# A change to a kernel

A Trainium2 kernel in raw Bass. Each change is traced through the code before it is run; then its result is given, and at the end why.

## The inputs

From the reference program:

~~~python
kernel_name = 'mk_recurrent_d2_jaxref_r8_1ca995'
~~~

The reference program's inputs, by name, type and shape:

~~~text
L0_attn_x: float32 [16, 256, 128]
L0_attn_W: float32 [128, 128]
L0_attn_b: float32 [128]
L0_ffn_shared_gate: float32 [256, 128]
L0_ffn_shared_up: float32 [256, 128]
L0_ffn_shared_down: float32 [128, 256]
L0_ffn_gate_w: float32 [8, 128, 256]
L0_ffn_up_w: float32 [8, 128, 256]
L0_ffn_down_w: float32 [8, 256, 128]
L0_ffn_router_w: float32 [8, 128]
L0_ffn_routing_bias: float32 [8]
L1_attn_Wqkv: float32 [128, 128]
L1_attn_temp: float32 [16, 1]
L1_attn_Wout: float32 [128, 128]
L1_attn_bout: float32 [128]
L1_ffn_Wp1: float32 [128, 128]
L1_ffn_bp1: float32 [128]
L1_ffn_Wp2: float32 [128, 8]
L1_ffn_bp2: float32 [8]
L1_ffn_W1: float32 [8, 128, 256]
L1_ffn_b1: float32 [8, 256]
L1_ffn_W2: float32 [8, 256, 128]
L1_ffn_b2: float32 [8, 128]
L1_ffn_Wo: float32 [128, 128]
L1_ffn_bo: float32 [128]
~~~

## The kernel

This version passes the check below. Parts that the changes do not touch are left out, as marked.

~~~python
from contextlib import ExitStack
import numpy as np
import concourse.bass as bass
from concourse import mybir
F32 = mybir.dt.float32
BF16 = mybir.dt.bfloat16
I32 = mybir.dt.int32
U32 = mybir.dt.uint32
ALU = mybir.AluOpType
ACT = mybir.ActivationFunctionType
AX = mybir.AxisListType.X
NB = 16
NT = 32
NE = 8
NU = 71
NG = 18
ROW = 130
NOWHERE = 1 << 20
EPS = 1e-5
CW, _c = {}, 0
for _n, _w in [("ident", 128), ("dist", 512), ("upper", 128), ("e8", 256), ("unit", 72), ("head", 16)]:
    CW[_n] = (_c, _c + _w)
    _c += _w
CK = _c
# ... lines 25 to 28 left out
AK = _c
# ... lines 30 to 34 left out
DK = _c
EK = 516
class Line:
    def __init__(self, sem):
        self.sem, self.count, self.steps, self.past = sem, 0, [], {}
    def wait(self, *toks):
        for t in toks:
            if t is None:
                continue
            if isinstance(t, list):
                self.wait(*t)
                continue
            sem, v = t
            if self.past.get(sem.name, 0) < v:
                self.past[sem.name] = v
                self.steps.append(lambda e, s=sem, n=v: e.wait_ge(s, n))
    def do(self, fn, *toks):
        self.wait(*toks)
        self.steps.append(fn)
    def tell(self, fn, *toks):
        self.wait(*toks)
        self.count += 1
        self.steps.append(lambda e, f=fn: f(e).then_inc(self.sem, 1))
        return (self.sem, self.count)
    def dma(self, fn, box, *toks):
        self.wait(*toks)
        box[1] += 16
        self.steps.append(lambda e, f=fn, s=box[0]: f(e).then_inc(s, 16))
        return (box[0], box[1])
    def run(self, e):
        for s in self.steps:
            s(e)
def mm(out, lhsT, rhs, start=True, stop=True):
    return lambda e: e.matmul(out, lhsT, rhs, start=start, stop=stop)
def tr(out, in_, ident):
    return lambda e: e.transpose(out, in_, ident)
def act(out, in_, func, bias=0.0, scale=1.0, accum=None):
    if accum is None:
        return lambda e: e.activation(out, in_, func, bias=bias, scale=scale)
    return lambda e: e.activation(out, in_, func, bias=bias, scale=scale, accum_out=accum)
def cp(out, in_):
    return lambda e: e.tensor_copy(out, in_)
def tt(out, a, b, op):
    return lambda e: e.tensor_tensor(out, a, b, op)
def ts(out, a, s1, s2=None, op0=ALU.mult, op1=None):
    if op1 is None:
        return lambda e: e.tensor_scalar(out, a, s1, None, op0)
    return lambda e: e.tensor_scalar(out, a, s1, s2, op0, op1)
def stt(out, a, s, b, op0, op1):
    return lambda e: e.scalar_tensor_tensor(out=out, in0=a, scalar=s, in1=b, op0=op0, op1=op1)
def ttr(out, a, b, op0, op1, init, accum):
    return lambda e: e.tensor_tensor_reduce(out, a, b, 1.0, init, op0, op1, accum)
def red(out, a, op, negate=False):
    if negate:
        return lambda e: e.tensor_reduce(out, a, AX, op, negate=True)
    return lambda e: e.tensor_reduce(out, a, AX, op)
def rcp(out, a):
    return lambda e: e.reciprocal(out, a)
def scan(out, a, b):
    return lambda e: e.tensor_tensor_scan(out, a, b, 0.0, ALU.mult, ALU.add)
def bc(ap, shape):
    return ap.unsqueeze(len(shape) - 1).broadcast_to(shape)
def program(nc, D, out):
    with ExitStack() as ctx:
        def sb(name, shape, dt=F32):
            return ctx.enter_context(nc.sbuf_tensor(name, shape, dt))
        def sem(name):
            return ctx.enter_context(nc.semaphore(name))
        X = sb("X", [128, NT, 128])
        XA = sb("XA", [128, NT, ROW])
        XB = sb("XB", [128, NT, ROW])
        XT = sb("XT", [128, NT * 128])
        FT = sb("FT", [128, NT * 128])
        F = sb("F", [128, NT, 128])
        S = sb("S", [128, NT, 128])
        SH = sb("SH", [128, NT, 128])
        C = sb("C", [128, CK])
        WA = sb("WA", [128, AK])
        WB = sb("WB", [128, 768])
        WE = sb("WE", [128, NE * 768])
        WD = sb("WD", [128, DK])
        DI = sb("DI", [128, 64], I32)
        E = sb("E", [128, 2, 2, 256])
        PR = sb("PR", [128, 2, 2, 256])
        PT = sb("PT", [128, 2, 2, 256])
        ST = sb("ST", [128, NT, 6])
        MV = sb("MV", [128, NT, 2])
        RS = sb("RS", [128, NT])
        NM = sb("NM", [128, NT])
        SU = sb("SU", [128, NT])
        EPSB = sb("EPSB", [128, 1])
        BFC = sb("BFC", [128, 3, 256], BF16)
        RW = sb("RW", [128, 12, 32])
        POS = sb("POS", [128, 2, NT], I32)
        NI = sb("NI", [128, 2, 8], I32)
        EU = sb("EU", [128, 72])
        EUI = sb("EUI", [128, 72], I32)
        ONE = sb("ONE", [128, 256])
        ZB = sb("ZB", [128, ROW])
        XS = sb("XS", [128, 4, 4, ROW])
        XG = sb("XG", [128, 2, 512])
        HT = sb("HT", [128, 3, 256])
        YS = sb("YS", [128, 8, 128])
        SG = FT[:, 0:1536].rearrange("p (a b) -> p a b", a=3)
        HH = FT[:, 1536:3072].rearrange("p (a b) -> p a b", a=3)
# ... lines 140 to 143 left out
        WS = xs_flat[:, 0:4 * EK].rearrange("p (a b) -> p a b", a=4)
        UC = xg_flat[:, 0:504].rearrange("p (u e) -> p u e", e=7)
        JK = xg_flat.rearrange("p (a b) -> p a b", a=4)
        PXP = YS[:, :, :].rearrange("p (a b) d -> p a b d", a=2)
        WE2 = WE[:, 0:4096]
        YC = XB_flat[:, 0:8 * 512].rearrange("p (b q d) -> p b q d", b=8, q=4)
        OT = WE[:, 4096:5120].rearrange("p (a b) -> p a b", a=2)
        LG = WE[:, 5120:5632].rearrange("p (c i h) -> p c i h", c=8, i=4)
        HB = WE[:, 5632:5888].rearrange("p (b h) -> p b h", h=16)
        MX = WE[:, 5888:5952].rearrange("p (c m) -> p c m", c=8)
        SM = sb("SM", [128, 8, 32])
        A1 = sb("A1", [128, 16])
        SEL = sb("SEL", [16, 6, 8])
        SELI = sb("SELI", [16, 8], U32)
        BO3 = sb("BO3", [128, 128])
        PS = [ctx.enter_context(nc.psum_tensor(f"PS{i}", [128, 512], F32)) for i in range(8)]
        xs = nc.dram_tensor("xs_scratch", [NG * 4 * 128, ROW], F32, kind="Internal").ap()
        yc = nc.dram_tensor("yc_scratch", [NB * 128 * 4, 128], F32, kind="Internal").ap()
        def c_(n):
            return C[:, CW[n][0]:CW[n][1]]
        def a_(n):
            return WA[:, AW[n][0]:AW[n][1]]
        def d_(n):
            return WD[:, DW[n][0]:DW[n][1]]
        ident = c_("ident")
        pe, dve, sc, po, sp = (Line(sem(n)) for n in ("pe", "dve", "act", "pool", "sp"))
        box = {}
        def dsem(name):
            if name not in box:
                box[name] = [sem("d_" + name), 0]
            return box[name]
        def load(dst, src, name, *toks):
            return sp.dma(lambda e: e.dma_start(dst, src), dsem(name), *toks)
        def tile(T, t, n=1):
            return T[:, t * 128:(t + n) * 128]
        free = [None] * 8
        x_in = []
        def load_x(c):
            for b in (2 * c, 2 * c + 1):
                tok = load(X[:, 2 * b:2 * b + 2, :].rearrange("p i d -> p (i d)"),
                           D["x"][b].rearrange("(p i) d -> p (i d)", i=2), f"x{c}")
            x_in.append(tok)
        load_x(0)
        l_id = load(C[:, 0:128], D["consts"][:, 0:128], "id")
        l_wa = load(WA[:, :], D["wa"], "wa")
        load_x(1)
        for c in range(2, 8):
            load_x(c)
        l_c = load(C[:, 128:CK], D["consts"][:, 128:CK], "c")
        l_di = load(DI[:, :], D["dest"], "di")
        z1 = po.tell(lambda e: e.memset(ZB[:, :], 0.0))
        z2 = po.tell(lambda e: e.memset(ZB[:, 128:129].bitcast(I32), NOWHERE), z1)
        l_fill = load(xs.rearrange("(u p) r -> p u r", p=128), ZB[:, :].unsqueeze(1).broadcast_to([128, NG * 4, ROW]),
                      "fill", z2, x_in)
        l_wb = load(WB[:, :], D["wb"], "wb")
        l_we = load(WE[:, :], D["we"], "we")
        l_wd = load(WD[:, :], D["wd"], "wd")
        k_eps = po.tell(lambda e: e.memset(EPSB[:, :], EPS))
        k_one = po.tell(lambda e: e.memset(ONE[:, :], 1.0))
        k_bf1 = po.tell(lambda e: e.memset(BFC[:, 1, :], 1.0))
        def stats(T, t0, n, *toks):
            def one(t):
                return lambda e: e.bn_stats(ST[:, t, :], T[:, t, :])
            def two_(t):
                return lambda e: e.bn_aggr(MV[:, t, :], ST[:, t, :])
            a = [dve.tell(one(t), *toks) for t in range(t0, t0 + n)]
            return [dve.tell(two_(t), a[t - t0]) for t in range(t0, t0 + n)][-1]
        xt_done, xa_done, xb_done, sd_done = [], [], [], []
        def spread_in(c):
            t0 = 4 * c
            mv = stats(X, t0, 4, x_in[c])
            sd_done.append(sc.tell(act(RS[:, t0:t0 + 4], MV[:, t0:t0 + 4, 1], ACT.Sqrt, bias=EPSB[:, :]), mv, k_eps))
        def norm_in(c):
            t0 = 4 * c
            rs = dve.tell(rcp(RS[:, t0:t0 + 4], RS[:, t0:t0 + 4]), sd_done[c])
            for t in range(t0, t0 + 4):
                xa = dve.tell(ts(XA[:, t, 0:128], X[:, t, :], MV[:, t, 0:1], RS[:, t:t + 1], ALU.subtract, ALU.mult), rs)
            xa_done.append(xa)
        def turn_in(c):
            k = c % 2
            for j in range(4):
                tok = pe.tell(tr(PS[k][:, j * 128:(j + 1) * 128], XA[:, 4 * c + j, 0:128], ident), xa_done[c], l_id, free[k])
            free[k] = sc.tell(act(tile(XT, 4 * c, 4), PS[k][:, :], ACT.Copy), tok)
            xt_done.append(free[k])
        ft_done, f_done = [], []
        def logits(c):
            for t in range(4 * c, 4 * c + 4):
                tok = pe.tell(mm(PS[2][:, 8 * t:8 * t + 8], tile(XT, t), a_("router")), xt_done[c], l_wa)
            return tok
        def project(c):
            k = 3 + c % 2
            ft = pe.tell(mm(PS[k][:, :], a_("w0"), tile(XT, 4 * c, 4)), free[k])
            free[k] = sc.tell(act(tile(FT, 4 * c, 4), PS[k][:, :], ACT.Identity, bias=a_("b0")), ft, l_wa)
            ft_done.append(free[k])
        def turn_f(c):
            k = 5 + c % 2
            for j in range(4):
                tok = pe.tell(tr(PS[k][:, j * 128:(j + 1) * 128], tile(FT, 4 * c + j), ident), ft_done[c], free[k])
            free[k] = sc.tell(act(F[:, 4 * c:4 * c + 4, :], PS[k][:, :].rearrange("p (t d) -> p t d", d=128), ACT.Copy), tok)
            f_done.append(free[k])
        EARLY = 4
# ... lines 245 to 260 left out
        def et(ap):
            return ap.rearrange("p (e t) -> p e t", e=NE)
        def te(ap):
            return ap.rearrange("p (e t) -> p t e", e=NE)
        def over_e(ap):
            return ap.unsqueeze(1).broadcast_to([128, NE, NT])
        lgs, prob, eq, cand, oh1, oh2, ex, pos = (R8[:, i, :] for i in range(8))
        m1, m2, i1, i2, rw, w1, w2 = (RW[:, i, :] for i in range(7))
# ... lines 269 to 273 left out
        free[2] = q
# ... lines 275 to 282 left out
        def top(p, m, i, oh, tok):
            tok = dve.tell(red(m, te(p), ALU.max), tok)
            tok = dve.tell(tt(et(eq), et(p), over_e(m), ALU.is_equal), tok)
            tok = dve.tell(tt(cand, eq, c_("e8"), ALU.mult), tok)
            tok = dve.tell(red(i, te(cand), ALU.min), tok)
            return dve.tell(tt(et(oh), et(c_("e8")), over_e(i), ALU.is_equal), tok)
# ... lines 289 to 308 left out
        free[7] = dve.tell(tt(pos, within, ex, ALU.add), q)
# ... lines 310 to 319 left out
        def scatter(dst, idx, src, name, bound, *toks):
            return po.dma(lambda e: e.indirect_dma_start(
                out=dst, out_offset=bass.IndirectOffsetOnAxis(ap=idx, axis=0), in_=src, in_offset=None,
                bounds_check=bound, oob_is_err=False), dsem(name), *toks)
# ... lines 324 to 347 left out
        def turn_p(b):
            k, kb = 3 + b % 2, b % 2
            for j in range(2):
                for i in range(2):
                    tok = pe.tell(tr(PS[k][:, j * 256 + i * 128:j * 256 + (i + 1) * 128],
                                     PR[:, kb, i, j * 128:(j + 1) * 128], ident), ex_done[b], free[k])
            pt_done[b] = tok
            free[k] = dve.tell(cp(PT[:, kb, :, :], PS[k][:, :].rearrange("p (j i) -> p j i", j=2)), tok, pv_read.get(b - 2))
# ... lines 356 to 376 left out
        def up(j):
            c, f = divmod(j, 2)
            k = 2 * (j % 2)
            g = pe.tell(mm(PS[k][:, :], WB[:, f * 128:(f + 1) * 128], tile(XT, 4 * c, 4)), l_wb, free[k])
            u = pe.tell(mm(PS[k + 1][:, :], WB[:, 256 + f * 128:256 + (f + 1) * 128], tile(XT, 4 * c, 4)), free[k + 1])
            free[k] = sc.tell(act(SG[:, j % 3, :], PS[k][:, :], ACT.Silu), g, sg_read.get(j - 3), sc_done[NB - 1],
                              sg_read.get(("e", NU - 1)))
            free[k + 1] = dve.tell(tt(HH[:, j % 3, :], SG[:, j % 3, :], PS[k + 1][:, :], ALU.mult), u, free[k],
                                   h_read.get(j - 3), ehr.get(NU - 1))
            sg_read[j] = h_done[j] = free[k + 1]
        def down(c):
            k = 4 + c % 2
            for t in range(4):
                for f in range(2):
                    tok = pe.tell(mm(PS[k][:, t * 128:(t + 1) * 128], HH[:, (2 * c + f) % 3, t * 128:(t + 1) * 128],
                                     WB[:, 512 + f * 128:512 + (f + 1) * 128], start=f == 0, stop=f == 1),
                                  h_done[2 * c + 1], free[k])
            h_read[2 * c] = h_read[2 * c + 1] = tok
            free[k] = sc.tell(act(SH[:, 4 * c:4 * c + 4, :], PS[k][:, :].rearrange("p (t d) -> p t d", d=128), ACT.Copy), tok)
            return free[k]
        def shared(c0, c1):
            for j in range(2 * c0, 2 * c1):
                up(j)
                if j % 2 == 0 and j > 2 * c0:
                    down(j // 2 - 1)
            return down(c1 - 1)
        LATE = 5
        shared(0, LATE)
        JL = 2 * LATE - 1
# ... lines 406 to 409 left out
        def fetch(g):
            n = nu[g]
            xs_in[g] = load(XS[:, g % 4, 0:n, :], xs[g * 512:g * 512 + n * 128, :].rearrange("(u p) r -> p u r", p=128),
                            f"xs{g % 4}", dispatched, xs_read.get(g - 4), y_out.get(4 * (g - 4) + 3))
        def turn_x(g):
            for j in range(nu[g]):
                tok = pe.tell(tr(PS[6][:, j * 128:(j + 1) * 128], XS[:, g % 4, j, 0:128], ident), xs_in[g], free[6])
            xs_read[g] = tok
            free[6] = sc.tell(act(XG[:, g % 2, 0:nu[g] * 128], PS[6][:, 0:nu[g] * 128], ACT.Copy), tok, xg_read.get(g - 2))
            xg_done[g] = free[6]
        reg = {}
        def pick(u):
            def f(e):
                reg[u] = e.value_load(EUI[0:1, u:u + 1], min_val=0, max_val=7 * 768)
            pe.do(f, experts, l_we)
        def gate_up(u):
            g, j = divmod(u, 4)
            k = u % 3
            pick(u)
            tok = pe.tell(lambda e: e.matmul(PS[k][:, :], XG[:, g % 2, j * 128:(j + 1) * 128], WE[:, bass.ds(reg[u], 512)],
                                             start=True, stop=True), xg_done[g], free[k])
            if j == nu[g] - 1:
                xg_read[g] = tok
            a = sc.tell(act(SG[:, u % 3, 0:256], PS[k][:, 0:256], ACT.Silu), tok, sg_read.get(("e", u - 3)), sg_read[JL])
            free[k] = dve.tell(tt(HH[:, u % 3, 0:256], SG[:, u % 3, 0:256], PS[k][:, 256:512], ALU.mult), a,
                               ehr.get(u - 3), h_read[JL])
            sg_read[("e", u)] = eh_done[u] = free[k]
        def turn_h(u):
            k = 3 + u % 2
            for f in range(2):
                tok = pe.tell(tr(PS[k][:, f * 128:(f + 1) * 128], HH[:, u % 3, f * 128:(f + 1) * 128], ident),
                              eh_done[u], free[k])
            ehr[u] = tok
            free[k] = dve.tell(cp(HT[:, u % 3, :], PS[k][:, 0:256]), tok, ht_read.get(u - 3))
            ht_done[u] = free[k]
        def down_e(u):
            g, j = divmod(u, 4)
            k = (5, 7)[u % 2]
            for f in range(2):
                tok = pe.tell(lambda e, f=f: e.matmul(PS[k][:, 0:128], HT[:, u % 3, f * 128:(f + 1) * 128],
                                                      WE[:, bass.ds(reg[u] + (512 + f * 128), 128)],
                                                      start=f == 0, stop=f == 1), ht_done[u], free[k])
            ht_read[u] = tok
            free[k] = sc.tell(act(YS[:, u % 8, :], PS[k][:, 0:128], ACT.Copy, scale=XS[:, g % 4, j, 129:130]), tok,
                              y_out.get(u - 8))
            ys_done[u] = free[k]
            y_out[u] = scatter(yc, XS[:, g % 4, j, 128:129].bitcast(U32), YS[:, u % 8, :], f"y{u % 8}", NB * 128 * 4 - 1,
                               ys_done[u])
        for g in range(3):
            fetch(g)
        turn_x(0)
        for u in range(NU + 3):
            if u < NU:
                gate_up(u)
                if u % 4 == 2 and u // 4 + 1 < NG:
                    turn_x(u // 4 + 1)
                if u % 4 == 3 and u // 4 + 3 < NG:
                    fetch(u // 4 + 3)
            if 2 <= u < NU + 2:
                turn_h(u - 2)
            if u >= 3:
                down_e(u - 3)
        routed = [y_out[u] for u in range(NU - 8, NU)]
        sh_done = shared(LATE, 8)
        NC = 8
        WT, W2, XNB = FT, WE2, SH
        yin, yt_read = {}, {}
        x1_mid, xn_done, xt1_done = {}, {}, {}
        bo3 = dve.tell(ts(BO3[:, :], d_("bo"), 0.3), l_wd)
        def four(T, c):
            return T[:, 4 * c:4 * c + 4, 0:128]
        def collect(c):
            for b in (2 * c, 2 * c + 1):
                yin[c] = load(YC[:, b % 8, :, :].rearrange("p q d -> p (q d)"),
                              yc.rearrange("(b p q) d -> b p (q d)", b=NB, q=4)[b], f"yt{b % 8 // 2}",
                              routed, yt_read.get(c - 4), dispatched)
        def end0(c):
            y = YC[:, 2 * (c % 4):2 * (c % 4) + 2, :, :].rearrange("p b (i s) d -> p b i s d", s=2)
            F4 = four(F, c).rearrange("p (b i) d -> p b i d", b=2)
            e = po if c % 2 else dve
            a = e.tell(tt(F4, y[:, :, :, 0, :], y[:, :, :, 1, :], ALU.add), yin[c], pv_read[NB - 1])
            yt_read[c] = a
            return a
        def gate0(c, a):
            t = dve.tell(tt(four(SH, c), four(SH, c), four(F, c), ALU.add), a, sh_done)
            return sc.tell(act(four(F, c), four(SH, c), ACT.Silu), t)
        def rest0(c):
            m = po.tell(tt(four(F, c), four(F, c), four(S, c), ALU.mult), gated[c], s_done[NB - 1])
            x1 = po.tell(tt(four(X, c), four(X, c), four(F, c), ALU.add), m)
            mv = stats(X, 4 * c, 4, x1)
            t = slice(4 * c, 4 * c + 4)
            rooted[c] = sc.tell(act(RS[:, t], MV[:, t, 1], ACT.Sqrt, bias=EPSB[:, :]), mv)
        def norm1(c):
            r = slice(4 * c, 4 * c + 4)
            rs = dve.tell(rcp(RS[:, r], RS[:, r]), rooted[c])
            for t in range(4 * c, 4 * c + 4):
                xn_done[c] = dve.tell(ts(XA[:, t, 0:128], X[:, t, :], MV[:, t, 0:1], RS[:, t:t + 1], ALU.subtract,
                                         ALU.mult), rs)
        def turn1(c):
            k = c % 2
            for i in range(4):
                tok = pe.tell(tr(PS[k][:, i * 128:(i + 1) * 128], XA[:, 4 * c + i, 0:128], ident), xn_done[c], free[k])
            free[k] = sc.tell(act(tile(XT, 4 * c, 4), PS[k][:, :], ACT.Copy), tok)
            xt1_done[c] = free[k]
        N2, RN, DOT, SPI = (SM[:, i, 0:16] for i in range(4))
        HM = SM[:, 4, 0:16]
        hm = dve.tell(tt(HM, c_("head"), d_("temp"), ALU.mult), l_wd, l_c)
        w_done, hb_done, lg_done, px_done, px_read, ot_done, ot_read, s1_done, w2_read = ({} for _ in range(9))
        heads_in, heads_out, n2_done, heads_ps = {}, {}, {}, {}
        def w2v(b):
            return W2[:, b * 256:(b + 1) * 256]
        def proj(c):
            k = 2 + c % 2
            tok = pe.tell(mm(PS[k][:, :], d_("qkv"), tile(XT, 4 * c, 4)), xt1_done[c], l_wd, free[k])
            for h in range(2):
                b = 2 * c + h
                n2 = sc.tell(act(w2v(b), PS[k][:, h * 256:(h + 1) * 256], ACT.Square, accum=N2[:, b:b + 1]),
                             tok, routed)
            free[k] = sc.tell(act(tile(WT, 4 * c, 4), PS[k][:, :], ACT.Copy), routed, h_read[15])
            w_done[c] = free[k]
            n2_done[c] = n2
        def weigh(c):
            bb, n2 = slice(2 * c, 2 * c + 2), n2_done[c]
            r = dve.tell(ts(RN[:, bb], N2[:, bb], 1e-24, None, ALU.max), n2)
            r = dve.tell(rcp(RN[:, bb], RN[:, bb]), r)
            hb_done[c] = dve.tell(tt(HB[:, bb, :], HM.unsqueeze(1).broadcast_to([128, 2, 16]),
                                     bc(RN[:, bb], [128, 2, 16]), ALU.mult), r, hm)
        def heads(c):
            k = 4 + c % 2
            for i in range(4):
                b = 2 * c + i // 2
                tok = pe.tell(mm(PS[k][:, i * 16:(i + 1) * 16], w2v(b)[:, i % 2 * 128:(i % 2 + 1) * 128], HB[:, b, :]),
                              hb_done[c], free[k])
            heads_ps[c] = tok
        def center(c):
            k = 4 + c % 2
            lg = PS[k][:, 0:64].rearrange("p (i h) -> p i h", i=4)
            m = dve.tell(red(MX[:, c, 0:4], lg, ALU.max), heads_ps[c])
            free[k] = dve.tell(tt(LG[:, c, :, :], lg, bc(MX[:, c, 0:4], [128, 4, 16]), ALU.subtract), m)
            heads_in[c] = free[k]
        def soft(c):
            heads_out[c] = sc.tell(act(LG[:, c, :, :], LG[:, c, :, :], ACT.Exp), heads_in[c])
        def share(c):
            m = dve.tell(red(MX[:, c, 4:8], LG[:, c, :, :], ALU.add), heads_out[c])
            m = dve.tell(rcp(MX[:, c, 4:8], MX[:, c, 4:8]), m)
            px_done[c] = dve.tell(tt(PXP[:, c % 2, :, :].rearrange("p i (h d) -> p i h d", d=8),
                                     bc(LG[:, c, :, :], [128, 4, 16, 8]),
                                     MX[:, c, 4:8].unsqueeze(2).unsqueeze(3).broadcast_to([128, 4, 16, 8]), ALU.mult),
                                  m, px_read.get(c - 2))
        def spread(c):
            k, ks = c % 2, 6
            for i in range(4):
                tok = pe.tell(tr(PS[k][:, i * 128:(i + 1) * 128], PXP[:, c % 2, i, :], ident), px_done[c], free[k])
            for i in range(4):
                t2 = pe.tell(mm(PS[ks][:, i // 2:i // 2 + 1], PXP[:, c % 2, i, :], ONE[:, 0:1], start=i % 2 == 0,
                                stop=i % 2 == 1), free[ks])
            px_read[c] = t2
            bb = slice(2 * c, 2 * c + 2)
            q = dve.tell(ts(SPI[:, bb], PS[ks][:, 0:2], 1e-8, None, ALU.add), t2)
            free[ks] = q
            d = []
            for h in range(2):
                b = 2 * c + h
                d.append(dve.tell(ttr(JK[:, b % 4, :], PS[k][:, h * 256:(h + 1) * 256], w2v(b), ALU.mult, ALU.add, 0.0,
                                      DOT[:, b:b + 1]), tok))
            q = dve.tell(rcp(SPI[:, bb], SPI[:, bb]), q)
            q = dve.tell(tt(DOT[:, bb], DOT[:, bb], SPI[:, bb], ALU.mult), q, d)
            q = dve.tell(ts(DOT[:, bb], DOT[:, bb], 1.0, None, ALU.add), q)
            q = dve.tell(rcp(DOT[:, bb], DOT[:, bb]), q)
            for h in range(2):
                b = 2 * c + h
                free[k] = dve.tell(stt(OT[:, c % 2, h * 256:(h + 1) * 256], PS[k][:, h * 256:(h + 1) * 256],
                                       DOT[:, b:b + 1], tile(WT, 2 * b, 2), ALU.mult, ALU.mult),
                                   q, w_done[c], ot_read.get(c - 2))
            ot_done[c] = free[k]
        def out1(c):
            k = 7
            for i in range(4):
                tok = pe.tell(mm(PS[k][:, i * 128:(i + 1) * 128], OT[:, c % 2, i * 128:(i + 1) * 128], d_("wout")),
                              ot_done[c], free[k])
            ot_read[c] = tok
            free[k] = dve.tell(tt(four(S, c), d_("bout").unsqueeze(1).broadcast_to([128, 4, 128]),
                                  PS[k][:, :].rearrange("p (i d) -> p i d", d=128), ALU.subtract), tok)
            s1_done[c] = free[k]
        for c in range(4):
            collect(c)
        gated, rooted, halves_in = {}, {}, {}
        for c in range(NC + 1):
            if c < NC:
                halves_in[c] = end0(c)
                if c + 4 < NC:
                    collect(c + 4)
            if c:
                gated[c - 1] = gate0(c - 1, halves_in[c - 1])
        for i in range(NC + 1):
            if i < NC:
                rest0(i)
            if 1 <= i:
                norm1(i - 1)
            if 3 <= i:
                weigh(i - 3)
            if 4 <= i:
                center(i - 4)
            if 1 <= i:
                turn1(i - 1)
            if 2 <= i:
                proj(i - 2)
            if 3 <= i:
                heads(i - 3)
        tok = pe.tell(mm(PS[7][:, 0:16], d_("wp1"), XT[:, 255::256]), l_wd, [xt1_done[c] for c in range(NC)], free[7])
        a1 = sc.tell(act(A1[:, :], PS[7][:, 0:16], ACT.Gelu, bias=d_("bp1")), tok)
        proj(7)
        weigh(6)
        heads(6)
        center(5)
        tok = pe.tell(mm(PS[7][0:16, 0:8], A1[:, :], d_("wp2")), a1)
        lt = SEL[:, 0, :]
        tok = dve.tell(tt(lt, PS[7][0:16, 0:8], d_("bp2")[0:16, :], ALU.add), tok)
        free[7] = tok
        tok = dve.tell(red(SEL[:, 1, 0:1], lt, ALU.max, negate=True), tok)
        tok = sc.tell(act(SEL[:, 2, :], lt, ACT.Exp, bias=SEL[:, 1, 0:1], accum=SEL[:, 3, 0:1]), tok)
        early = 6
        for c in range(early):
            soft(c)
        weigh(7)
        center(6)
        heads(7)
        tok = dve.tell(rcp(SEL[:, 3, 0:1], SEL[:, 3, 0:1]), tok)
        tok = dve.tell(ts(SEL[:, 2, :], SEL[:, 2, :], SEL[:, 3, 0:1]), tok)
        tok = dve.tell(lambda e: e.max(SEL[:, 4, :], SEL[:, 2, :]), tok)
        chosen = dve.tell(lambda e: e.max_index(SELI[:, :], SEL[:, 4, :], SEL[:, 2, :]), tok)
        ws_in, ws_read = {}, {}
        def expert1(b):
            s = b % 4
            def f(e):
                v = e.value_load(SELI[b:b + 1, 0:1], min_val=0, max_val=7)
                return e.dma_start(WS[:, s, :], D["w1"][bass.ds(v, 1)].rearrange("o p k -> p (o k)"))
            ws_in[b] = sp.dma(f, dsem(f"ws{s}"), chosen, routed, ws_read.get(b - 4))
        for b in range(4):
            expert1(b)
        H1 = E
        RT = PT
        xnb_done, h1_done, h1_read, rt_done, rt_read, t_done = {}, {}, {}, {}, {}, {}
        for c in range(NC):
            xnb_done[c] = po.tell(tt(four(XNB, c), four(XA, c), BO3[:, :].unsqueeze(1).broadcast_to([128, 4, 128]), ALU.add),
                                  xn_done[c], bo3)
        def ff_up(b):
            k, s = 2 + b % 2, b % 4
            for f in range(2):
                tok = pe.tell(mm(PS[k][:, f * 256:(f + 1) * 256], WS[:, s, f * 128:(f + 1) * 128], tile(XT, 2 * b, 2)),
                              ws_in[b], free[k])
            for f in range(2):
                free[k] = sc.tell(act(H1[:, b % 2, f, :], PS[k][:, f * 256:(f + 1) * 256], ACT.Gelu,
                                      bias=WS[:, s, 512 + f:513 + f]), tok, h1_read.get(b - 2))
            h1_done[b] = free[k]
        def ff_down(b):
            k, s = 4, b % 4
            for f in range(2):
                tok = pe.tell(mm(PS[k][:, 0:256], WS[:, s, 256 + f * 128:256 + (f + 1) * 128], H1[:, b % 2, f, :],
                                 start=f == 0, stop=f == 1), h1_done[b], free[k])
            h1_read[b] = tok
            free[k] = sc.tell(act(RT[:, b % 2, 0, :], PS[k][:, 0:256], ACT.Identity, bias=WS[:, s, 514:515]), tok,
                              rt_read.get(b - 2))
            rt_done[b] = ws_read[b] = free[k]
            if b + 4 < NB:
                expert1(b + 4)
        def ff_out(b):
            k, h, c = 5, b % 2, b // 2
            for i in range(2):
                tok = pe.tell(mm(PS[k][:, (2 * h + i) * 128:(2 * h + i + 1) * 128], RT[:, b % 2, 0, i * 128:(i + 1) * 128],
                                 d_("wo")), rt_done[b], free[k])
            rt_read[b] = tok
            if h == 1:
                free[k] = dve.tell(stt(four(XNB, c), PS[k][:, :].rearrange("p (i d) -> p i d", i=4), 0.3,
                                       four(XNB, c), ALU.mult, ALU.add), tok, xnb_done[c])
                t_done[c] = free[k]
        stored = []
        def end1(c, last):
            g = sc.tell(act(four(F, c), four(XNB, c), ACT.Silu), t_done[c])
            e = dve if last else po
            m = e.tell(tt(four(F, c), four(F, c), four(S, c), ALU.mult), g, s1_done[c])
            a = e.tell(tt(four(X, c), four(X, c), four(F, c), ALU.add), m)
            for b in (2 * c, 2 * c + 1):
                stored.append(load(out[b].rearrange("(p i) d -> p (i d)", i=2),
                                   X[:, 2 * b:2 * b + 2, :].rearrange("p i d -> p (i d)"), "out", a))
        share(0)
        share(1)
        center(7)
        for c in range(early, NC):
            soft(c)
        for b in range(NB + 3):
            if b % 2 == 0 and b < NB:
                c = b // 2
                spread(c)
                if c + 2 < NC:
                    share(c + 2)
            if b < NB:
                ff_up(b)
            if b % 2 == 1 and b < NB:
                out1(b // 2)
            if 1 <= b < NB + 1:
                ff_down(b - 1)
            if 2 <= b < NB + 2:
                ff_out(b - 2)
                if b - 2 == 11:
                    for c in range(5):
                        end1(c, False)
        for c in range(5, NC):
            end1(c, c != 5)
        sp.wait(stored[-1], dispatched, l_fill, [y_out[u] for u in range(NU)])
        block = ctx.enter_context(nc.Block())
        @block.sync
        def _(e):
            sp.run(e)
        @block.tensor
        def _(e):
            pe.run(e)
        @block.vector
        def _(e):
            dve.run(e)
        @block.scalar
        def _(e):
            sc.run(e)
        @block.gpsimd
        def _(e):
            po.run(e)
# ... lines 736 to 738 left out
    def put(name, a):
        c[:, CW[name][0]:CW[name][1]] = a
# ... lines 741 to 751 left out
def layout(a):
    def rep(v):
        return np.broadcast_to(v.reshape(1, -1), (128, v.size))
    def halves(m):
        return np.concatenate([m[0:128], m[128:256]], axis=1)
# ... lines 757 to 763 left out
    wd = np.concatenate([a["L1_attn_Wqkv"].T, a["L1_attn_Wout"].T, a["L1_ffn_Wp1"], a["L1_ffn_Wp2"],
                         a["L1_ffn_bp1"].reshape(128, 1), rep(a["L1_ffn_bp2"]), rep(temp), rep(a["L1_attn_bout"]),
                         a["L1_ffn_Wo"], rep(a["L1_ffn_bo"])], axis=1)
    w1 = np.stack([np.concatenate([a["L1_ffn_W1"][e], halves(a["L1_ffn_W2"][e]), a["L1_ffn_b1"][e].reshape(2, 128).T,
                                   a["L1_ffn_b2"][e].reshape(128, 1), np.zeros((128, 1), np.float32)], axis=1)
                   for e in range(8)])
    return {"x": a["L0_attn_x"], "consts": consts, "dest": dest, "wa": wa, "wb": wb, "we": we, "wd": wd, "w1": w1}
def kernel(**inputs):
    import concourse.bacc as bacc
    from concourse.bass_utils import run_bass_kernel_spmd as run
    nc = bacc.Bacc("TRN2", target_bir_lowering=False, num_devices=1)
    arrays = {n: np.ascontiguousarray(v) for n, v in layout({k: np.asarray(v) for k, v in inputs.items()}).items()}
    aps = {n: nc.dram_tensor(f"in_{n}", v.shape, mybir.dt.from_np(v.dtype), kind="ExternalInput").ap()
           for n, v in arrays.items()}
    out = nc.dram_tensor("out_0", (16, 256, 128), F32, kind="ExternalOutput").ap()
    program(nc, aps, out)
    r = run(nc, [{f"in_{n}": v for n, v in arrays.items()}], core_ids=[0])
    return r.results[0]["out_0"]
~~~

## The check

Each version is built for the chip and then run in the instruction-level simulator with its race detector on. The run must end, and the outputs must be finite and agree with the reference within bounds. A version can fail by a data race, a semaphore race, a deadlock, NaN or inf, wrong values, a read of memory that it has not written, or a refusal by the build. The simulator fills memory that was never written with NaN and refuses most reads of bytes that still belong to an earlier tile. The race detector takes semaphore waits and drains, with what follows from them, as order. Queue order serves between TensorE's matmuls and transposes, except in the row-tile case below; on another engine it does not order a compute instruction's write after an earlier compute instruction's read, whatever the distance. It also counts as data races, when nothing orders them, two engines on one PSUM bank and 32-partition quadrant, reads included; two matmuls from different row tiles of one tiling mode into one bank and quadrant; and two Pool instructions in which different Q7 cores both read or both write the same 16 partitions, the cores being counted from each operand's start partition. A wait on an engine's compute instruction covers its earlier compute instructions. Most reads of SBUF or PSUM bytes last written under another tensor's name are refused, padding included.

## Change 1, to the kernel above

~~~diff
--- before.py
+++ after.py
@@ -153,8 +153,8 @@
         MX = WE[:, 5888:5952].rearrange("p (c m) -> p c m", c=8)
         SM = sb("SM", [128, 8, 32])
         A1 = sb("A1", [128, 16])
-        SEL = sb("SEL", [16, 6, 8])
-        SELI = sb("SELI", [16, 8], U32)
+        SEL = sb("SEL", [8, 2, 5, 8])
+        SELI = sb("SELI", [8, 2, 8], U32)
         BO3 = sb("BO3", [128, 128])
         PS = [ctx.enter_context(nc.psum_tensor(f"PS{i}", [128, 512], F32)) for i in range(8)]
         xs = nc.dram_tensor("xs_scratch", [NG * 4 * 128, ROW], F32, kind="Internal").ap()
@@ -474,8 +474,11 @@
         NC = 8
         WT, W2, XNB = FT, WE2, SH
         yin, yt_read = {}, {}
-        x1_mid, xn_done, xt1_done = {}, {}, {}
+        x1_done, x1_mid, xn_done, xt1_done = {}, {}, {}, {}
+        HALF = 4
+        turned = [0]
         bo3 = dve.tell(ts(BO3[:, :], d_("bo"), 0.3), l_wd)
+        half_b = dve.tell(ts(d_("bout"), d_("bout"), 0.5), l_wd)
         def four(T, c):
             return T[:, 4 * c:4 * c + 4, 0:128]
         def collect(c):
@@ -496,9 +499,14 @@
         def rest0(c):
             m = po.tell(tt(four(F, c), four(F, c), four(S, c), ALU.mult), gated[c], s_done[NB - 1])
             x1 = po.tell(tt(four(X, c), four(X, c), four(F, c), ALU.add), m)
-            mv = stats(X, 4 * c, 4, x1)
-            t = slice(4 * c, 4 * c + 4)
-            rooted[c] = sc.tell(act(RS[:, t], MV[:, t, 1], ACT.Sqrt, bias=EPSB[:, :]), mv)
+            x1_done[c] = x1
+        def stats1(c):
+            x1_mid[c] = stats(X, 4 * c, 4, x1_done[c])
+        def root1(c, n=1):
+            t = slice(4 * c, 4 * c + 4 * n)
+            r = sc.tell(act(RS[:, t], MV[:, t, 1], ACT.Sqrt, bias=EPSB[:, :]), x1_mid[c + n - 1])
+            for i in range(c, c + n):
+                rooted[i] = r
         def norm1(c):
             r = slice(4 * c, 4 * c + 4)
             rs = dve.tell(rcp(RS[:, r], RS[:, r]), rooted[c])
@@ -506,7 +514,7 @@
                 xn_done[c] = dve.tell(ts(XA[:, t, 0:128], X[:, t, :], MV[:, t, 0:1], RS[:, t:t + 1], ALU.subtract,
                                          ALU.mult), rs)
         def turn1(c):
-            k = c % 2
+            k = c % 2 if c < HALF else 1 - turned[0] % 2
             for i in range(4):
                 tok = pe.tell(tr(PS[k][:, i * 128:(i + 1) * 128], XA[:, 4 * c + i, 0:128], ident), xn_done[c], free[k])
             free[k] = sc.tell(act(tile(XT, 4 * c, 4), PS[k][:, :], ACT.Copy), tok)
@@ -519,7 +527,7 @@
         def w2v(b):
             return W2[:, b * 256:(b + 1) * 256]
         def proj(c):
-            k = 2 + c % 2
+            k = 2 + c % 2 if c < HALF else 7
             tok = pe.tell(mm(PS[k][:, :], d_("qkv"), tile(XT, 4 * c, 4)), xt1_done[c], l_wd, free[k])
             for h in range(2):
                 b = 2 * c + h
@@ -534,15 +542,17 @@
             r = dve.tell(rcp(RN[:, bb], RN[:, bb]), r)
             hb_done[c] = dve.tell(tt(HB[:, bb, :], HM.unsqueeze(1).broadcast_to([128, 2, 16]),
                                      bc(RN[:, bb], [128, 2, 16]), ALU.mult), r, hm)
+        def heads_bank(c):
+            return 4 + c % 2 if c < HALF else 6
         def heads(c):
-            k = 4 + c % 2
+            k = heads_bank(c)
             for i in range(4):
                 b = 2 * c + i // 2
                 tok = pe.tell(mm(PS[k][:, i * 16:(i + 1) * 16], w2v(b)[:, i % 2 * 128:(i % 2 + 1) * 128], HB[:, b, :]),
                               hb_done[c], free[k])
             heads_ps[c] = tok
         def center(c):
-            k = 4 + c % 2
+            k = heads_bank(c)
             lg = PS[k][:, 0:64].rearrange("p (i h) -> p i h", i=4)
             m = dve.tell(red(MX[:, c, 0:4], lg, ALU.max), heads_ps[c])
             free[k] = dve.tell(tt(LG[:, c, :, :], lg, bc(MX[:, c, 0:4], [128, 4, 16]), ALU.subtract), m)
@@ -558,6 +568,7 @@
                                   m, px_read.get(c - 2))
         def spread(c):
             k, ks = c % 2, 6
+            turned[0] = c
             for i in range(4):
                 tok = pe.tell(tr(PS[k][:, i * 128:(i + 1) * 128], PXP[:, c % 2, i, :], ident), px_done[c], free[k])
             for i in range(4):
@@ -588,8 +599,8 @@
                 tok = pe.tell(mm(PS[k][:, i * 128:(i + 1) * 128], OT[:, c % 2, i * 128:(i + 1) * 128], d_("wout")),
                               ot_done[c], free[k])
             ot_read[c] = tok
-            free[k] = dve.tell(tt(four(S, c), d_("bout").unsqueeze(1).broadcast_to([128, 4, 128]),
-                                  PS[k][:, :].rearrange("p (i d) -> p i d", d=128), ALU.subtract), tok)
+            free[k] = dve.tell(stt(four(S, c), PS[k][:, :].rearrange("p (i d) -> p i d", d=128), -0.5,
+                                   d_("bout").unsqueeze(1).broadcast_to([128, 4, 128]), ALU.mult, ALU.add), tok, half_b)
             s1_done[c] = free[k]
         for c in range(4):
             collect(c)
@@ -601,56 +612,68 @@
                     collect(c + 4)
             if c:
                 gated[c - 1] = gate0(c - 1, halves_in[c - 1])
-        for i in range(NC + 1):
-            if i < NC:
-                rest0(i)
-            if 1 <= i:
+        def select_in(g):
+            tok = pe.tell(mm(PS[7][:, 0:8], d_("wp1"), XT[:, 255 + 2048 * g:2048 * (g + 1):256]), l_wd,
+                          [xt1_done[c] for c in range(HALF * g, HALF * (g + 1))], free[7])
+            a = sc.tell(act(A1[:, 8 * g:8 * g + 8], PS[7][:, 0:8], ACT.Gelu, bias=d_("bp1")), tok)
+            free[7] = a
+            return a
+        def select_mid(g, a1):
+            tok = pe.tell(mm(PS[7][0:8, 16:24], A1[:, 8 * g:8 * g + 8], d_("wp2")), a1, free[7])
+            tok = dve.tell(tt(SEL[:, g, 0, :], PS[7][0:8, 16:24], d_("bp2")[0:8, :], ALU.add), tok)
+            free[7] = tok
+            tok = dve.tell(red(SEL[:, g, 1, 0:1], SEL[:, g, 0, :], ALU.max, negate=True), tok)
+            sel_in[g] = sc.tell(act(SEL[:, g, 2, :], SEL[:, g, 0, :], ACT.Exp, bias=SEL[:, g, 1, 0:1],
+                                    accum=SEL[:, g, 3, 0:1]), tok)
+        def select_out(g):
+            tok = dve.tell(rcp(SEL[:, g, 3, 0:1], SEL[:, g, 3, 0:1]), sel_in[g])
+            tok = dve.tell(ts(SEL[:, g, 2, :], SEL[:, g, 2, :], SEL[:, g, 3, 0:1]), tok)
+            tok = dve.tell(lambda e: e.max(SEL[:, g, 4, :], SEL[:, g, 2, :]), tok)
+            chosen[g] = dve.tell(lambda e: e.max_index(SELI[:, g, :], SEL[:, g, 4, :], SEL[:, g, 2, :]), tok)
+            experts1()
+        sel_in, chosen, ws_in, ws_read = {}, {}, {}, {}
+        def expert1(b):
+            s, g = b % 4, b // 8
+            def f(e):
+                v = e.value_load(SELI[b % 8:b % 8 + 1, g, 0:1], min_val=0, max_val=7)
+                return e.dma_start(WS[:, s, :], D["w1"][bass.ds(v, 1)].rearrange("o p k -> p (o k)"))
+            ws_in[b] = sp.dma(f, dsem(f"ws{s}"), chosen[g], routed, ws_read.get(b - 4))
+        def experts1():
+            b = len(ws_in)
+            while b < NB and b // 8 in chosen and (b < 4 or b - 4 in ws_read):
+                expert1(b)
+                b = len(ws_in)
+        for c in range(NC):
+            rest0(c)
+        for i in range(HALF + 4):
+            if i < HALF:
+                stats1(i)
+                root1(i)
+            if 1 <= i <= HALF:
                 norm1(i - 1)
-            if 3 <= i:
+            if 3 <= i < HALF + 3:
                 weigh(i - 3)
             if 4 <= i:
                 center(i - 4)
-            if 1 <= i:
+            if 1 <= i <= HALF:
                 turn1(i - 1)
-            if 2 <= i:
+            if i == HALF:
+                a1 = select_in(0)
+            if 2 <= i < HALF + 2:
                 proj(i - 2)
-            if 3 <= i:
+            if i == HALF + 1:
+                stats1(HALF)
+                select_mid(0, a1)
+            if 3 <= i < HALF + 3:
                 heads(i - 3)
-        tok = pe.tell(mm(PS[7][:, 0:16], d_("wp1"), XT[:, 255::256]), l_wd, [xt1_done[c] for c in range(NC)], free[7])
-        a1 = sc.tell(act(A1[:, :], PS[7][:, 0:16], ACT.Gelu, bias=d_("bp1")), tok)
-        proj(7)
-        weigh(6)
-        heads(6)
-        center(5)
-        tok = pe.tell(mm(PS[7][0:16, 0:8], A1[:, :], d_("wp2")), a1)
-        lt = SEL[:, 0, :]
-        tok = dve.tell(tt(lt, PS[7][0:16, 0:8], d_("bp2")[0:16, :], ALU.add), tok)
-        free[7] = tok
-        tok = dve.tell(red(SEL[:, 1, 0:1], lt, ALU.max, negate=True), tok)
-        tok = sc.tell(act(SEL[:, 2, :], lt, ACT.Exp, bias=SEL[:, 1, 0:1], accum=SEL[:, 3, 0:1]), tok)
-        early = 6
-        for c in range(early):
+        for c in range(HALF):
             soft(c)
-        weigh(7)
-        center(6)
-        heads(7)
-        tok = dve.tell(rcp(SEL[:, 3, 0:1], SEL[:, 3, 0:1]), tok)
-        tok = dve.tell(ts(SEL[:, 2, :], SEL[:, 2, :], SEL[:, 3, 0:1]), tok)
-        tok = dve.tell(lambda e: e.max(SEL[:, 4, :], SEL[:, 2, :]), tok)
-        chosen = dve.tell(lambda e: e.max_index(SELI[:, :], SEL[:, 4, :], SEL[:, 2, :]), tok)
-        ws_in, ws_read = {}, {}
-        def expert1(b):
-            s = b % 4
-            def f(e):
-                v = e.value_load(SELI[b:b + 1, 0:1], min_val=0, max_val=7)
-                return e.dma_start(WS[:, s, :], D["w1"][bass.ds(v, 1)].rearrange("o p k -> p (o k)"))
-            ws_in[b] = sp.dma(f, dsem(f"ws{s}"), chosen, routed, ws_read.get(b - 4))
-        for b in range(4):
-            expert1(b)
+        stats1(HALF + 1)
+        select_out(0)
         H1 = E
         RT = PT
         xnb_done, h1_done, h1_read, rt_done, rt_read, t_done = {}, {}, {}, {}, {}, {}
-        for c in range(NC):
+        def widen(c):
             xnb_done[c] = po.tell(tt(four(XNB, c), four(XA, c), BO3[:, :].unsqueeze(1).broadcast_to([128, 4, 128]), ALU.add),
                                   xn_done[c], bo3)
         def ff_up(b):
@@ -671,51 +694,92 @@
             free[k] = sc.tell(act(RT[:, b % 2, 0, :], PS[k][:, 0:256], ACT.Identity, bias=WS[:, s, 514:515]), tok,
                               rt_read.get(b - 2))
             rt_done[b] = ws_read[b] = free[k]
-            if b + 4 < NB:
-                expert1(b + 4)
+            experts1()
         def ff_out(b):
             k, h, c = 5, b % 2, b // 2
             for i in range(2):
                 tok = pe.tell(mm(PS[k][:, (2 * h + i) * 128:(2 * h + i + 1) * 128], RT[:, b % 2, 0, i * 128:(i + 1) * 128],
                                  d_("wo")), rt_done[b], free[k])
             rt_read[b] = tok
-            if h == 1:
+            v = [PS[k][:, 256 * i:256 * i + 256].rearrange("p (i d) -> p i d", i=2) for i in range(2)]
+            if c == NC - 1:
+                t_done[b] = dve.tell(stt(XNB[:, 2 * b:2 * b + 2, :], v[h], 0.3, XNB[:, 2 * b:2 * b + 2, :], ALU.mult, ALU.add),
+                                     tok, xnb_done[c])
+                if h == 1:
+                    free[k] = t_done[b]
+            elif h == 1:
                 free[k] = dve.tell(stt(four(XNB, c), PS[k][:, :].rearrange("p (i d) -> p i d", i=4), 0.3,
                                        four(XNB, c), ALU.mult, ALU.add), tok, xnb_done[c])
-                t_done[c] = free[k]
+                t_done[b - 1] = t_done[b] = free[k]
         stored = []
-        def end1(c, last):
-            g = sc.tell(act(four(F, c), four(XNB, c), ACT.Silu), t_done[c])
+        def end1(b, n, last):
+            r = slice(2 * b, 2 * b + 2 * n)
+            g = sc.tell(act(F[:, r, :], XNB[:, r, :], ACT.Tanh, scale=0.5), t_done[b])
+            g = dve.tell(stt(F[:, r, :], F[:, r, :], 1.0, XNB[:, r, :], ALU.add, ALU.mult), g)
             e = dve if last else po
-            m = e.tell(tt(four(F, c), four(F, c), four(S, c), ALU.mult), g, s1_done[c])
-            a = e.tell(tt(four(X, c), four(X, c), four(F, c), ALU.add), m)
-            for b in (2 * c, 2 * c + 1):
-                stored.append(load(out[b].rearrange("(p i) d -> p (i d)", i=2),
-                                   X[:, 2 * b:2 * b + 2, :].rearrange("p i d -> p (i d)"), "out", a))
-        share(0)
-        share(1)
-        center(7)
-        for c in range(early, NC):
-            soft(c)
+            m = e.tell(tt(F[:, r, :], F[:, r, :], S[:, r, :], ALU.mult), g, s1_done[b // 2])
+            a = e.tell(tt(X[:, r, :], X[:, r, :], F[:, r, :], ALU.add), m)
+            for i in range(b, b + n):
+                stored.append(load(out[i].rearrange("(p i) d -> p (i d)", i=2),
+                                   X[:, 2 * i:2 * i + 2, :].rearrange("p i d -> p (i d)"), "out", a))
+        for c in range(HALF):
+            widen(c)
+        def shares():
+            c = len(px_done)
+            while c < NC and c in heads_out and (c < 2 or c - 2 in px_read):
+                share(c)
+                c = len(px_done)
+        shares()
+        def late(i):
+            H = HALF
+            if i == 0:
+                stats1(H + 2)
+            if i == 1:
+                stats1(H + 3)
+                root1(H, 4)
+            if 2 <= i < 6:
+                norm1(H + i - 2)
+            if 3 <= i < 7:
+                turn1(H + i - 3)
+            if i == 6:
+                hold.append(select_in(1))
+            if 4 <= i < 8:
+                proj(H + i - 4)
+            if i == 7:
+                select_mid(1, hold[0])
+            if 5 <= i < 9:
+                weigh(H + i - 5)
+                heads(H + i - 5)
+            if 6 <= i < 10:
+                center(H + i - 6)
+            if i == 9:
+                for c in range(H, NC):
+                    soft(c)
+                    widen(c)
+                shares()
+                select_out(1)
+        hold, step = [], 0
         for b in range(NB + 3):
             if b % 2 == 0 and b < NB:
                 c = b // 2
                 spread(c)
-                if c + 2 < NC:
-                    share(c + 2)
+                shares()
             if b < NB:
                 ff_up(b)
             if b % 2 == 1 and b < NB:
                 out1(b // 2)
+            for _ in range(2 if b > 0 else 1):
+                if step < 10:
+                    late(step)
+                    step += 1
             if 1 <= b < NB + 1:
                 ff_down(b - 1)
             if 2 <= b < NB + 2:
                 ff_out(b - 2)
-                if b - 2 == 11:
-                    for c in range(5):
-                        end1(c, False)
-        for c in range(5, NC):
-            end1(c, c != 5)
+            if b >= 4 and b % 2 == 0 and b < NB + 2:
+                end1(b - 4, 2, False)
+            if b >= NB + 1:
+                end1(b - 3, 1, True)
         sp.wait(stored[-1], dispatched, l_fill, [y_out[u] for u in range(NU)])
         block = ctx.enter_context(nc.Block())
         @block.sync
~~~

### Trace

**Step 1. Diff hunks in order.**
- SEL becomes [8,2,5,8] and SELI [8,2,8]: two groups of eight batches.
- `half_b` halves `d_("bout")` in place in WD; `turned`, `HALF = 4`, `x1_done` are new.
- rest0 is split into `stats1` (ST, MV) and `root1` (RS).
- turn1 uses bank `1 - turned[0] % 2` for c >= 4; proj uses bank 7; heads and center use bank 6.
- spread records `turned[0]`; its banks are still c % 2 and 6.
- out1 writes S as -0.5*PS + bout/2.
- Selection is split into select_in/mid/out, and expert1 is driven by `experts1`.
- ff_out: for c = 7, each half of bank 5 is evacuated separately.
- end1 uses Tanh plus an stt, per batch range.
- Chunks 4 to 7 move into `late(step)` inside the b loop, and share goes through `shares`.

**Step 2. Selection shapes.** `XT[:, 255 + 2048 * g:2048 * (g + 1):256]` gives columns 255..2047 for g=0 and 2303..4095 for g=1, eight each. Batch b's last token sits at 256b+255, so rows b % 8 match. SEL index 4 is the last of five. The max input holds eight values. SELI is written by `max_index` before `value_load`, which waits for `chosen[g]`. This closes.

**Step 3. Algebra of the gate.** F becomes (tanh(x/2)+1)*x, twice silu(x). S becomes (bout - PS)/2. The product equals the old one. `half_b` waits for l_wd, and out1 waits for half_b. The stt has one PSUM tensor input and one SBUF input, which is legal on VectorE. Closed.

**Step 4. Forward references or a deadlock?** late(0) runs at b=0, late(1,2) at b=1, (3,4) at b=2, (5,6) at b=3, (7,8) at b=4, (9) at b=5. spread(4) at b=8 needs px_done[4]: soft(4) and `shares()` run in late(9), with px_read[2] set at b=4. expert1(8) needs chosen[1] (b=5) and ws_read[4] (ff_down(4), b=5, after late). end1(0,2) at b=4 needs t_done[0], set by ff_out(1) at b=3, and s1_done[0] from b=1. Every token is taken from an instruction already issued, so no cycle of waits appears.

**Step 5. In-place buffers.** Does out1 write S before Pool has read the old S? `stats1(c)` on VectorE waits for x1_done[c], a Pool token later than the read of S, and it is issued before out1(c). Does widen overwrite SH before ScalarE reads it? Pool's rest0 waited for `gated[c]`, the Silu that reads SH. Both close.

**Step 6. Bank 7.** select_in(1) at i=6 sets free[7] to its Gelu. proj(6) then waits for free[7] and sets it to the ScalarE copy. proj(7) and select_mid(1) at i=7 each wait for free[7], and select_mid sets it to the DVE add. out1 waits for it too. The chain holds.

**Step 7. Bank 6 in late.** Is center(c) issued before heads(c+1) takes the same bank? The order in `late` is:
`if 5 <= i < 9: weigh(H + i - 5); heads(H + i - 5)`, then `if 6 <= i < 10: center(H + i - 6)`.
- i=5 (b=3): heads(4) writes PS6 columns 0:64 after free[6], which is the DVE read of spread(1). Nothing updates free[6], since heads stores only `heads_ps[4]`.
- i=6 (b=3): weigh(5), then heads(5) writes PS6 columns 0:64. Its waits are hb_done[5] and the same old free[6].
- Only afterwards is center(4) issued: `red(MX[:, c, 0:4], lg, ALU.max)` waits for heads_ps[4] and reads PS6 columns 0:64.

Could hb_done[5] order the pair? It is a DVE token of weigh(5), earlier on the queue than center(4)'s reads, so it says nothing about them. center(4) waits for heads_ps[4] alone, which does not cover heads(5). Both directions are open: TensorE writes bank 6 while VectorE reads it, over all four quadrants. With alternating banks 4 and 5, as in chunks 0 to 3, heads(c+1) does not write the bank that center(c) reads; with bank 6 alone it does.

**Step 8. Later trips on bank 6.** At b=4, spread(2) comes first and writes PS6 after free[6] = center(4)'s subtract. center(5) comes only in late(7), so heads(5)'s logits are also overwritten by the spread sums. In the same late(7), heads(6) again precedes center(5). The fault repeats for 6 and 7.

**Step 9. Bank 5 in ff_out.** For b=14 (c=7, h=0) VectorE reads columns 0:256 of PS5 and stores t_done[14], while `if h == 1: free[k] = t_done[b]` leaves free[5] at the value from b=13. ff_out(15) on TensorE writes columns 256:512, waiting for free[5] and rt_done[15]. rt_done[15] is a ScalarE token from ff_down(15), issued before end1 makes ScalarE wait for t_done[14]. No wait ties the write to the read. The Trainium skill's PSUM page says that two engines on one bank and quadrant collide even on disjoint columns. This is a second unordered pair.

**Step 10. Banks 0 and 1.** At b=2, spread(1) uses bank 1 and turn1(4), turn1(5) need late(3), late(4): bank 1-1=0, with free[0] renewed by each copy. At b=3, turn1(6) and turn1(7) also take bank 0. spread(2) waits for that free[0]. This one holds.

**Step 11. Weighing.** The pair heads(5)/center(4) on bank 6 is met first, at b=3, and no wait on any schedule orders it; the bank 5 pair follows at the end. The overwritten logits would also give wrong values, but the unordered access is the earlier report. The forecast is a data race on PSUM bank 6.

Verdict before the run: it fails with a data race (chance of passing: 2 in 100).

### Result

The version failed with a data race.

~~~text
PsumBankConflict: PSUM bank conflict (core 0): PE WRITE(PS6) and the earlier DVE READ(PS6) both use PSUM bank 6, partitions 0-31, and nothing orders them: the earlier instruction is DVE instruction #602 and engine PE is only synchronized with DVE instructions through #600.
Prior Instruction I-4639 : DVE TensorTensor wait:S[dve]>=562 out=[dt.float32@WE_set+5376:[[6144, 128], [1, 64]]] in=[dt.float32@PS6_set:[[512, 128], [1, 64]], dt.float32@WE_set+5920:[[6144, 128], [1, 4], [0, 16]]] op=AluOpType.subtract  update:S[dve]++1
Current Instruction I-3393 :  PE Matmult wait:S[dve]>=561 out=[dt.float32@PS6_set:[[512, 128], [1, 16]]] in=[dt.float32@WE_set+5792:[[6144, 128], [1, 16]], dt.float32@WE_set+2560:[[6144, 128], [1, 128]]] start_tensor_calc=True stop_tensor_calc=True tile_size=(128, 128) tile_position=(0, 0)  update:S[pe]++1
~~~

## Trying a fix

Steps 7 and 8 found this: dve>=561 is hb_done[5], HB offset 5792 is batch 10, so heads(5) writes bank 6; LG offset 5376 is center(4)'s subtract, #602 beyond #600. Each center must precede the next heads or spread. Step 9's bank 5 pair needs free[5] renewed.

~~~diff
--- before.py
+++ after.py
@@ -706,6 +706,5 @@
                 t_done[b] = dve.tell(stt(XNB[:, 2 * b:2 * b + 2, :], v[h], 0.3, XNB[:, 2 * b:2 * b + 2, :], ALU.mult, ALU.add),
                                      tok, xnb_done[c])
-                if h == 1:
-                    free[k] = t_done[b]
+                free[k] = t_done[b]
             elif h == 1:
                 free[k] = dve.tell(stt(four(XNB, c), PS[k][:, :].rearrange("p (i d) -> p i d", i=4), 0.3,
@@ -751,6 +750,5 @@
                 weigh(H + i - 5)
                 heads(H + i - 5)
-            if 6 <= i < 10:
-                center(H + i - 6)
+                center(H + i - 5)
             if i == 9:
                 for c in range(H, NC):
~~~

center(c) now follows heads(c) in the same late step, so free[6] is its subtract before heads(c+1) or spread(2) takes the bank, and no logits are overwritten. ff_out(15) now waits for the read of batch 14. Every new wait names an instruction already issued, so no deadlock arises; soft(4) to soft(7) still come after all centers. No space is added. The remaining risk is a race that the first report hid. Chance of passing: 88 in 100.

The patched version passed the check.

The passing run bears out moving center and storing `free[k]` for batch 14, but only together: the bank 5 line was not tested alone, and the patched version was not run on a chip. The patch cures the fault by supplying the missing order. In `late`, center(c) on VectorE is now issued right after heads(c) on TensorE, and ff_out(15) waits for batch 14's read. Both halves of chunk 7 are still evacuated separately.

## Why change 1 failed

The rule is in the check and in the Trainium skill's PSUM page: two engines on one bank and quadrant need an order, reads included and disjoint columns too.

Before the change, `k = 4 + c % 2` gave heads(c+1) the other bank, and center(c) had renewed `free[k]` before heads(c+2) took the same one. In `ff_out`, a single VectorE read came after both halves were written, and its token was stored.

A chip would be harmed (not run). An overlap is a bank collision with wrong data, and heads(5) can also overwrite chunk 4's logits in columns 0:64 before they are read.

The trace in hindsight. The forecast was right. Step 7 decided it, naming the exact pair, the stale `free[6]` and the useless `hb_done[5]`.

The failing run settles the bank 6 pair only. Step 8's overwriting by spread(2) follows from the code but is not shown by that run. The patched version removes it, since center(5) is now issued in the same late step as heads(5), ahead of spread(2).

Step 9's second fault, ff_out(15) against the read of b=14 in bank 5, also follows from the code and was not reached by the report. The patched version sets `free[k] = t_done[b]` for both halves.

To carry over. When a change folds alternating PSUM banks into one, or splits one read of a bank into several, check that the next write into the same bank and quadrant waits for every earlier read there by another engine, here through a token stored in `free`. Check also that nothing overwrites bytes that are still to be read.
